# A change to a kernel

A Trainium2 kernel in raw Bass. Each change is traced through the code before it is run; then its result is given, and at the end why.

## The inputs

From the reference program:

~~~python
kernel_name = 'mk_decoder_preln_d1_seqx_r2_07b9dd'
~~~

The reference program's inputs, by name, type and shape:

~~~text
x: float32 [2, 2048, 512]
ctx_1024: float32 [2, 154, 512]
L0_attn_w_qkv: float32 [512, 1536]
L0_attn_proj_matrix: float32 [16, 32, 128]
L0_attn_w_out: float32 [512, 512]
L0_attn_b_out: float32 [512]
L0_xattn_Wq: float32 [512, 512]
L0_xattn_bq: float32 [512]
L0_xattn_Wk: float32 [512, 512]
L0_xattn_bk: float32 [512]
L0_xattn_Wv: float32 [512, 512]
L0_xattn_bv: float32 [512]
L0_xattn_Wo: float32 [512, 512]
L0_xattn_bo: float32 [512]
L0_ffn_router_w: float32 [512, 8]
L0_ffn_w_gate: float32 [8, 512, 256]
L0_ffn_w_up: float32 [8, 512, 256]
L0_ffn_w_down: float32 [8, 256, 512]
L0_ffn_ws_gate: float32 [512, 512]
L0_ffn_ws_up: float32 [512, 512]
L0_ffn_ws_down: float32 [512, 512]
~~~

## The kernel

This version passes the check below. Parts that the changes do not touch are left out, as marked.

~~~python
import itertools
from contextlib import ExitStack
import concourse.bass as bass
import numpy as np
from concourse import mybir
F32 = mybir.dt.float32
F32R = mybir.dt.float32r
BF16 = mybir.dt.bfloat16
ALU = mybir.AluOpType
ACT = mybir.ActivationFunctionType
AX = mybir.AxisListType
P = 128
HI, LO = 0, 1
PASSES = ((HI, HI), (HI, LO), (LO, HI))
D = 512
C = D // P
H = 16
HD = D // H
HG = P // HD
G = H // HG
F = 128
TB = 512
TT = TB // P
KEYS = 154
KREM = KEYS - P
KPAD = 32
CTXW = P + KPAD + P
# ... lines 28 to 30 left out
UNITS = E + 2
# ... lines 32 to 35 left out
QSLOTS = 8
# ... lines 37 to 44 left out
def x3_part(x3_dram, n):
    per = C * TB // X3_PART
    return x3_dram[n // per][:, n % per * X3_PART:(n % per + 1) * X3_PART]
def constants():
    ident = np.eye(P, dtype=np.float32)
# ... lines 50 to 56 stand in the diff
            spread[32 * quad[p] + g, g, p] = 1
    pick = (np.arange(P)[:, None] % HD == np.arange(E)).astype(np.float32)
# ... lines 59 to 65 stand in the diff
def decoder_kernel(nc, a, out):
    NB = a["x"].shape[0]
    BLK = a["x"].shape[1] // TB
    NBLK = NB * BLK
    x_blk = a["x"].rearrange("b (k t p) d -> (b k) p t d", t=TT, p=P)
    out_bat = out.rearrange("b (n p) d -> b p n d", p=P)
# ... lines 72 to 78 stand in the diff
    with ExitStack() as whole:
        ident = whole.enter_context(nc.sbuf_tensor("ident", [P, P], F32))
        half = whole.enter_context(nc.sbuf_tensor("half", [P, TT], F32))
        bk = whole.enter_context(nc.sbuf_tensor("bk", [P, C], F32))
        stage = whole.enter_context(nc.sbuf_tensor("stage", [P, 3 * C * D], F32))
        q_out = [whole.enter_context(nc.semaphore(f"q_out{n}")) for n in range(2)]
        xq_out = [whole.enter_context(nc.semaphore(f"xq_out{n}")) for n in range(2)]
        x2_out = [whole.enter_context(nc.semaphore(f"x2_out{n}")) for n in range(2)]
        x3_out = whole.enter_context(nc.semaphore("x3_out"))
        first = First()
        first.bk = bk
        with ExitStack() as places:
            def place(name, shape, dt=F32):
                return places.enter_context(nc.sbuf_tensor("first_" + name, shape, dt))
            place("skipped", [P, 2 * FT * D * 2])
            with nc.sbuf_tensor("first_keys", [P, H * (P + KPAD)], F32), nc.sbuf_tensor("first_ctx", [P, C, CTXW], F32) as ctx:
# ... lines 95 to 100 left out
        for name in ("ctx_in", "x_in", "const_in", "sum_set", "w_hi", "w_lo", "t_set"):
            first.sems[name] = whole.enter_context(nc.semaphore("first_" + name))
        with ExitStack() as linear:
            kv_w = linear.enter_context(nc.sbuf_tensor("kv_w", [P, NB, H, HD], F32))
            ks_w = linear.enter_context(nc.sbuf_tensor("ks_w", [P, NB, H, HD], F32))
            f_w = linear.enter_context(nc.sbuf_tensor("f_w", [3 * HD, H, F], F32R))
            qk3 = linear.enter_context(nc.sbuf_tensor("qk3", [3 * HD, H, TB], F32R))
            q_in = [linear.enter_context(nc.semaphore(f"li_q_in{g}")) for g in range(G)]
            with nc.sbuf_tensor("w_kv", [P, 2, 2, C, D], F32R) as w_kv:
                pass
            qp = linear.enter_context(nc.sbuf_tensor("qp", [P, QSLOTS, TB], F32))
            with nc.sbuf_tensor("qp_rest", [P, H - QSLOTS, TB], F32) as qp_rest:
                pass
            wq = linear.enter_context(nc.sbuf_tensor("wq", [P, 2, C, D], F32R))
# ... lines 115 to 123 stand in the diff
    def __init__(self):
        self.sems = {}
# ... lines 126 to 128 left out
def load_group(sp, q_dram, b, g, q3, landed):
    cols = slice(g * HG * TB, (g + 1) * HG * TB)
    for r, part in enumerate((HI, LO, HI)):
        sp.dma_start(q3[r * HD:(r + 1) * HD].bitcast(F32).rearrange("p h t -> p (h t)")[:, cols],
                     q_dram[b, part][:, cols]).then_inc(landed, 16)
def project(nc, a, NBLK, BLK, x_blk, q_dram, ident, f_w, k3, q_in, q_out, kv_w, ks_w, w_kv, first_heads, half,
            stage):
    NB = NBLK // BLK
    STEPS = G * TT
# ... lines 138 to 180 left out
    for key in itertools.chain(*LAST_STEPS):
# ... lines 182 to 184 left out
    JOBS = [(0, "T", t) for t in range(TT)]
# ... lines 186 to 190 left out
    for key in JOBS:
# ... lines 192 to 194 left out
    with ExitStack() as ctx:
        def sb(name, shape, dt=F32):
            return ctx.enter_context(nc.sbuf_tensor("pr_" + name, shape, dt))
        def sem(name):
            return ctx.enter_context(nc.semaphore("pr_" + name))
# ... lines 200 to 217 left out
        f_in, next_in, const_in, const_set = sem("f_in"), sem("next_in"), sem("const_in"), sem("const_set")
        zero_set = sem("zero_set")
# ... lines 220 to 225 left out
        def bank_of(key):
            return pj[POS[key] % BANKS]
# ... lines 228 to 237 left out
        with nc.Block() as block:
# ... lines 239 to 405 left out
                def norm(m, t):
                    dve.wait_ge(rstd_set, m + 1)
                    nc.vector.tensor_scalar(x[:, t], x[:, t], mv[:, t, 0:1], rstd[:, t:t + 1],
                                            ALU.subtract, ALU.mult).then_inc(xn_set, 1)
# ... lines 410 to 510 left out
            def _(pe):
                def bank_free(key):
                    n = POS[key] - BANKS
                    if n >= 0 and JOBS[n][1] == "V":
                        pe.wait_ge(act_read, ACT_AT[JOBS[n]])
                    elif n >= 0:
                        pe.wait_ge(dve_read, DVE_AT[JOBS[n]])
                def piece(key, lo, hi):
# ... lines 519 to 523 left out
                    for n in range(lo, hi):
# ... lines 525 to 534 left out
                        else:
                            c, (s, m) = n // 3, PASSES[n % 3]
                            g = key[2]
                            cols = slice(g * P, (g + 1) * P)
# ... lines 539 to 578 left out
                def kv(i, n):
# ... lines 580 to 584 left out
                    first, last = i % BLK == 0 and n == 0, i % BLK == BLK - 1 and t == TT - 1
# ... lines 586 to 617 left out
                            head(HG * (g - 1) + t)
                for t in range(TT):
# ... lines 620 to 637 stand in the diff
        m = {"XQ": i - 1, "ND": i + 1 if job[1] < G - 1 else i}.get(job[0], i)
        return m if 0 <= m < NBLK else None
    JOBS = []
    for i in range(-1, NBLK + 1):
        for s in range(SLOTS):
            for job in PLAN[s]:
                m = block_of(i, job)
                if job[0] != "ND" and m is not None and (len(job) == 2 or job[2] == 0):
                    JOBS.append((m, *job[:2]))
    POS = {key: n for n, key in enumerate(JOBS)}
    with ExitStack() as ctx:
        def sb(name, shape, dt=F32):
            return ctx.enter_context(nc.sbuf_tensor("li_" + name, shape, dt))
        def sem(name):
            return ctx.enter_context(nc.semaphore("li_" + name))
        wo = sb("wo", [P, 2, C, D], F32R)
# ... lines 654 to 661 stand in the diff
        den = sb("den", [P, 2, TB])
        xq = sb("xq", [P, 2, 2, TB], F32R)
# ... lines 664 to 668 left out
        pause = sb("pause", [P, 1])
        h_bank = [ctx.enter_context(nc.psum_tensor(f"li_h_bank{n}", [P, 512], F32)) for n in range(HBANKS)]
# ... lines 671 to 692 stand in the diff
            engine.wait_ge(num_full, n // HG + 1 if n < QSLOTS else (n + H - QSLOTS) // HG + 1)
        def turns(slot):
# ... lines 695 to 697 left out
        with nc.Block() as block:
            @block.sync
            def _(sp):
                def load_q(b, g):
                    sp.wait_ge(h_full, H * (b - 2) + HG * (g + 1))
                    if b == NBLK - 1 and g == 0:
                        for landed in q_out:
                            sp.wait_ge(landed, 16 * Q_DMAS * NBLK)
                    load_group(sp, q_dram, b, g, q3, q_in[g])
                def query_out(m, g):
# ... lines 708 to 720 stand in the diff
                        sp.wait_ge(o_taken, TT * (i + 1))
                        sp.dma_start(x1_dram[i], x[:].rearrange("p t d -> p (t d)")).then_inc(x1_out, 16)
                    if now and s == 7 and i + 1 < NBLK:
                        sp.wait_ge(x1_out, 16 * (i + 1))
                        sp.wait_ge(xn_set, TT * (i + 1))
                        sp.dma_start(x[:], x_blk[i + 1]).then_inc(x_in, 16)
                    if i == NBLK - 1 and s == 0:
                        sp.wait_ge(h_full, H * (NBLK - 1))
# ... lines 729 to 731 left out
                    if i == 0 and s == 7:
                        sp.wait_ge(wo_lo, 1)
                        sp.wait_ge(wq_lo, 1)
                        for n, name in enumerate(("WkT", "WvT", "WoT")):
                            sp.dma_start(staged(stage, n), a[name].rearrange("(c p) n -> p c n", p=P)).then_inc(next_in, 16)
                turns(slot)
                sp.wait_ge(next_in, 48)
                sp.wait_ge(scaled, 1)
                sp.wait_ge(x1_out, 16 * NBLK)
            @block.gpsimd
# ... lines 742 to 762 stand in the diff
                        pool.wait_ge(norm_hi, G * i + g + 1)
                        nc.gpsimd.tensor_tensor(u_att[:, LO, g], num[:, g], u_att[:, HI, g].bitcast(F32), ALU.subtract)\
                            .then_inc(norm_lo, 1)
# ... lines 766 to 772 left out
            def _(act):
                def take_num(b, g):
                    act.wait_ge(num_full, G * b + g + 1)
                    if b:
                        act.wait_ge(norm_lo, G * (b - 1) + g + 1)
                    nc.scalar.copy(num[:, g], p_num[:]).then_inc(num_taken, 1)
# ... lines 779 to 797 stand in the diff
                        act.wait_ge(xq_full, G * i)
                    elif t == 0:
                        for out in q_out:
                            act.wait_ge(out, 16 * Q_DMAS * NBLK)
                    act.wait_ge(t_full, TT * i + t + 1)
                    nc.scalar.copy(u_ln[:, HI, :, t * P:(t + 1) * P],
# ... lines 804 to 810 stand in the diff
                    nc.scalar.activation(xq[:, g % 2, HI], bank_of(m, "XQ", g)[:], ACT.Identity, bias=bq[:, g:g + 1])\
                        .then_inc(xq_hi, 1)
                def slot(i, s, ahead, now, behind):
                    if i == -1 and s == 0:
                        nc.scalar.copy(wo[:, HI], staged(stage, 1)).then_inc(wo_hi, 1)
                    for h in range(PER * s, PER * (s + 1) if ahead else 0):
# ... lines 817 to 824 stand in the diff
                            .then_inc(bent_set, 1)
                        act.wait_ge(bent_set, n + 1)
                        nc.scalar.activation(qp[:, n % QSLOTS], qp[:, n % QSLOTS], ACT.Exp, scale=-1.0)\
                            .then_inc(exp_set, 1)
                    if i == 0 and s == 3:
                        act.wait_ge(num_full, G)
                        nc.scalar.copy(wq[:, HI], staged(stage, 2)).then_inc(wq_hi, 1)
                    if now and s == 0:
# ... lines 833 to 855 stand in the diff
                    if (ahead or i == -1) and s == 7:
                        take_num(i + 1, 2)
                    if now and s == 7:
                        turned(i, 2)
                        turned(i, 3)
                turns(slot)
            @block.vector
            def _(dve):
# ... lines 864 to 874 stand in the diff
                    dve.wait_ge(o_full, n + 1)
                    nc.vector.tensor_tensor(x[:, t], x[:, t], bank_of(i, "O", t)[:], ALU.add).then_inc(o_taken, 1)
                    dve.wait_ge(o_taken, n + 1)
                    nc.vector.bn_stats(stats[:, t], x[:, t]).then_inc(stats_set, 1)
                    dve.wait_ge(stats_set, n + 1)
                    nc.vector.tensor_copy(pause[:], half[:, 0:1])
                    nc.vector.bn_aggr(mv[:, t], stats[:, t]).then_inc(aggr_set, 1)
                    dve.wait_ge(aggr_set, 2 * n + 1)
                    nc.vector.tensor_scalar(mv[:, t, 1:2], mv[:, t, 1:2], EPS, None, ALU.add).then_inc(aggr_set, 1)
                def norm(i, t):
                    n = TT * i + t
                    dve.wait_ge(rstd_set, n + 1)
                    if n >= 2:
                        dve.wait_ge(t_full, n - 1)
                    nc.vector.tensor_scalar(xn[:, t % 2], x[:, t], mv[:, t, 0:1], rstd[:, t:t + 1],
                                            ALU.subtract, ALU.mult).then_inc(xn_set, 1)
                def turned(i, t):
                    part = slice(t * P, (t + 1) * P)
                    dve.wait_ge(turn_hi, TT * i + t + 1)
                    nc.vector.tensor_tensor(u_ln[:, LO, :, part], bank_of(i, "T", t)[:].rearrange("p (c n) -> p c n", c=C),
                                            u_ln[:, HI, :, part].bitcast(F32), ALU.subtract).then_inc(turn_lo, 1)
# ... lines 896 to 900 left out
                def query(m, g):
                    dve.wait_ge(xq_hi, G * m + g + 1)
                    nc.vector.scalar_tensor_tensor(xq[:, g % 2, LO], bank_of(m, "XQ", g)[:], bq[:, g:g + 1],
                                                   xq[:, g % 2, HI].bitcast(F32), ALU.add, ALU.subtract)\
                        .then_inc(xq_taken, 1)
                def slot(i, s, ahead, now, behind):
# ... lines 907 to 922 stand in the diff
                    if s == 3 and behind:
# ... lines 924 to 943 stand in the diff
                            .then_inc(wo_lo, 1)
                    if i == 2 and s == 3:
                        dve.wait_ge(next_in, 48)
                        nc.vector.tensor_scalar(staged(stage, 0), staged(stage, 0), float(HD) ** -0.5, None, ALU.mult)\
                            .then_inc(scaled, 1)
                    if i == 0 and s == 3:
# ... lines 950 to 961 stand in the diff
                def bank_free(key):
                    n = POS[key] - BANKS
                    if n >= 0:
                        m, kind, index = JOBS[n]
                        pe.wait_ge(TAKEN[kind], 4 * m + index + 1)
                def head(b, h):
                    n = H * (b - 1) + h
                    if h % HG == 0:
                        pe.wait_ge(q_in[h // HG], 48 * (b + 1))
# ... lines 971 to 973 left out
                def attend_group(b, g):
# ... lines 975 to 980 left out
                    for j in range(HG):
                        mm = nc.tensor.matmul(p_den[j * HD:(j + 1) * HD, :], ks_w[:, b // BLK, HG * g + j], slot_of(j),
# ... lines 983 to 985 left out
                        pe.wait_ge(num_taken, n)
                    for j in range(HG):
# ... lines 988 to 1001 stand in the diff
                    if i == 0 and t == 0 and lo == 0:
                        pe.wait_ge(wo_lo, 1)
                    for n in range(lo, hi):
                        g, (s, m) = n // 3, PASSES[n % 3]
                        if t == 0 and n % 3 == 0:
                            pe.wait_ge(norm_lo, G * i + g + 1)
                        mm = nc.tensor.matmul(bank_of(i, "O", t)[:], u_att[:, s, g, t * P:(t + 1) * P], wo[:, m, g],
# ... lines 1009 to 1015 left out
                        mm = nc.tensor.transpose(bank_of(i, "T", t)[:, c * P:(c + 1) * P], xn[:, t % 2, c * P:(c + 1) * P],
                                                 ident[:])
                    mm.then_inc(t_full, 1)
                def queries(i, g, lo, hi):
# ... lines 1020 to 1027 left out
                        mm = nc.tensor.matmul(bank_of(i, "XQ", g)[:], wq[:, s, c, g * P:(g + 1) * P], u_ln[:, m, c],
                                              start=(n == 0), stop=(n == MM - 1))
                    if hi == MM:
                        mm.then_inc(xq_full, 1)
                def slot(i, s, ahead, now, behind):
                    for h in range(PER * s, PER * (s + 1) if ahead else 0):
                        head(i + 1, h)
                    for job in PLAN[s]:
# ... lines 1036 to 1042 stand in the diff
    if part == FT:
        return units[e][:, 2 * C * FE:UNIT]
    return units[e][:, 0:2 * C * FE].rearrange("p (c f n) -> p f c n", f=FT, n=P)[:, part]
def unit_slot(stage, part):
    return stage[:, part * X3_PART:(part + 1) * X3_PART]
def attend_cross(nc, a, NB, BLK, x1_dram, xq_dram, x2_dram, x3_dram, rec_dram, xq_out, x2_out, x3_out, ident, half, stage,
                 first):
    NBLK = NB * BLK
    N = G * NBLK
    QRING = 3
    K3 = 3 * HD
    KW = P + KPAD
    SU = HG + 1
    PIECES = [[(t, j) for j in range(3)] for t in range(TT)] + [[(t, 3) for t in range(3)], [(3, 3)]]
    MU = len(PIECES)
    SBANKS, TBANKS, BANKS = 3, 2, 2
    ON_ACT = (0, 3)
    ON_DVE = (1, 2, 4)
    O_LAG, T_LAG = 5, 6
    STEPS = range(-1, N + T_LAG)
# ... lines 1063 to 1070 left out
    JOBS = [("CK", 0, g) for g in range(G)] + [("CV", 0, n) for n in range(2)]
# ... lines 1072 to 1078 left out
    for key in JOBS:
        at = ACT_AT if key[0] in ("T", "R") else DVE_AT
        at[key] = len(at) + 1
    with ExitStack() as ctx:
        def sb(name, shape, dt=F32):
            return ctx.enter_context(nc.sbuf_tensor("cr_" + name, shape, dt))
        def sem(name):
            return ctx.enter_context(nc.semaphore("cr_" + name))
        wo = sb("wo", [P, 2, C, D], F32R)
        k_w = sb("k_w", [K3, NB, HG, G, KW], F32R)
        v_w = sb("v_w", [P, NB, D])
        v_rem = sb("v_rem", [P, NB, G, HG, HD])
        bias = sb("bias", [P, D])
# ... lines 1092 to 1103 stand in the diff
        bv = sb("bv", [P, D])
        den = sb("den", [P, 2, TT, H])
        top = sb("top", [P, 2, TT, HG])
        small = sb("small", [P, 2 * HG])
# ... lines 1108 to 1112 left out
        s_bank = [ctx.enter_context(nc.psum_tensor(f"cr_s_bank{n}", [P, 512], F32)) for n in range(SBANKS)]
        t_bank = [ctx.enter_context(nc.psum_tensor(f"cr_t_bank{n}", [P, 512], F32)) for n in range(TBANKS)]
        bank = [ctx.enter_context(nc.psum_tensor(f"cr_bank{n}", [P, 512], F32)) for n in range(BANKS)]
        p_num = ctx.enter_context(nc.psum_tensor("cr_p_num", [P, 512], F32))
        w_hi, w_lo, const_in, late_in, zero_set = sem("w_hi"), sem("w_lo"), sem("const_in"), sem("late_in"), sem("zero_set")
        next_in, ctx_in, bk_set = sem("next_in"), first.sems["ctx_in"], sem("bk_set")
        k_hi, v_set, k_in = sem("k_hi"), sem("v_set"), sem("k_in")
        x_in = [sem(f"x_in{n}") for n in range(2)]
        q_in = [sem(f"q_in{n}") for n in range(QRING)]
        filled, dve_read, act_read = sem("filled"), sem("dve_read"), sem("act_read")
# ... lines 1123 to 1129 stand in the diff
        rstd_set, xn_set = sem("rstd_set"), sem("xn_set")
        wk, wv, wo_raw = [staged(stage, n) for n in range(3)]
        K_COLS = 2 * G * KW
        rough = (num[:, 0].rearrange("p g t -> p (g t)"), stage[:, 2 * C * D:3 * C * D])
# ... lines 1134 to 1142 left out
        def bank_of(*key):
            return bank[POS[key] % BANKS]
# ... lines 1145 to 1153 left out
        with nc.Block() as block:
            @block.sync
            def _(sp):
                def load_q(n):
# ... lines 1158 to 1162 left out
                    src = xq_dram[n // G].rearrange("s (j d) (g t) -> s d g j t", j=HG, g=G)
# ... lines 1164 to 1184 left out
                def spread_rec(i):
                    sp.wait_ge(act_read, ACT_AT[("R", i)])
                    sp.dma_start(rec_dram[i], rec_row[:]).then_inc(row_out, 16)
                    sp.wait_ge(row_out, 16 * (i + 1))
                    if i:
                        sp.wait_ge(divided, TT * i)
                    rows = rec_dram[i].rearrange("(g j) t -> j g t", j=HG)
                    for j in range(HG):
                        sp.dma_start(rec[j * HD:(j + 1) * HD], rows[j:j + 1].broadcast_to([HD, G, TB])).then_inc(rec_in, 16)
# ... lines 1194 to 1208 left out
                        .then_inc(first.sems["const_in"], 16)
# ... lines 1210 to 1218 left out
                for n in STEPS:
# ... lines 1220 to 1231 left out
                    if live(n) and n % G == G - 1:
                        spread_rec(n // G)
                    if live(n - T_LAG) and (n - T_LAG) % TT == TT - 1:
# ... lines 1235 to 1242 stand in the diff
                    elif m >= TT:
                        pool.wait_ge(x_in[m % 2], 16 * (m // 2 - 1))
                    nc.gpsimd.tensor_tensor(x[:, m % TT], x[:, m % TT], bias[:], ALU.add).then_inc(xb_set, 1)
                def normalise(m):
                    i, cols = m // TT, tile_cols(m)
                    if m % TT == 0:
                        pool.wait_ge(num_taken, G * (i + 1))
                        pool.wait_ge(rec_in, 16 * HG * (i + 1))
                    nc.gpsimd.tensor_tensor(num[:, i % 2, :, cols], num[:, i % 2, :, cols], rec[:, :, cols], ALU.mult)\
                        .then_inc(divided, 1)
                def normalised_high(m):
                    i, cols = m // TT, tile_cols(m)
# ... lines 1255 to 1258 left out
                def normalised_low(m):
                    i, cols = m // TT, tile_cols(m)
# ... lines 1261 to 1267 left out
                def first_sums():
# ... lines 1269 to 1275 left out
                    nc.gpsimd.tensor_tensor(s2, s1, a11, ALU.subtract).then_inc(sum_set, 1)
                    pool.wait_ge(sum_set, 2)
                    nc.gpsimd.tensor_tensor(s4, a12, s2, ALU.subtract).then_inc(sum_set, 1)
                    nc.gpsimd.tensor_tensor(s3, a11, a21, ALU.subtract).then_inc(sum_set, 1)
                def first_low(js):
                    sources = first_sources()
                    for j in js:
                        pool.wait_ge(first.sems["w_hi"], j + 1)
                        nc.gpsimd.tensor_tensor(first.wg[:, 0, j, LO], sources[j], first.wg[:, 0, j, HI].bitcast(F32),
                                                ALU.subtract).then_inc(first.sems["w_lo"], 1)
# ... lines 1286 to 1291 stand in the diff
                        normalised_high(n - 4)
                        normalised_low(n - 4)
# ... lines 1294 to 1301 left out
            def _(act):
                def context(b, g):
                    if b == 0 and g == 0:
                        act.wait_ge(bk_set, 1)
                    act.wait_ge(filled, POS[("CK", b, g)] + 1)
                    nc.scalar.activation(k_nat[b][:, HI, g], bank_of("CK", b, g)[:, 0:KW], ACT.Identity,
# ... lines 1308 to 1320 stand in the diff
                    last.then_inc(s_read, 1)
                def turned_weights(n, j):
                    if n >= 2:
                        act.wait_ge(num_full, n - 1)
                    act.wait_ge(t_full, SU * n + j + 1)
                    nc.scalar.copy(ring[:, n % 2, j], t_bank[(SU * n + j) % TBANKS][:]).then_inc(t_act, 1)
                def rec_out(i):
                    act.wait_ge(filled, POS[("R", i)] + 1)
                    if i:
                        act.wait_ge(row_out, 16 * i)
                    nc.scalar.copy(rec_row[:], bank_of("R", i)[0:H, :]).then_inc(act_read, 1)
                def turned(m):
                    if m % TT == 0 and m:
                        act.wait_ge(x3_out, 16 * (m // TT))
                    act.wait_ge(filled, POS[("T", m)] + 1)
                    nc.scalar.copy(x3[:, :, tile_cols(m)], bank_of("T", m)[:].rearrange("p (c n) -> p c n", c=C))\
                        .then_inc(act_read, 1)
# ... lines 1338 to 1344 left out
                for n in range(-1, N):
                    ahead, now = live(n + 1), live(n)
# ... lines 1347 to 1390 left out
            def _(dve):
# ... lines 1392 to 1439 left out
                def add_out(m):
                    dve.wait_ge(xb_set, m + 1)
                    dve.wait_ge(filled, POS[("O", m)] + 1)
                    nc.vector.tensor_tensor(x[:, m % TT], x[:, m % TT], bank_of("O", m)[:], ALU.add).then_inc(dve_read, 1)
# ... lines 1444 to 1452 left out
                def norm(m):
                    t = m % TT
                    dve.wait_ge(rstd_set, m + 1)
                    if m >= 2:
                        dve.wait_ge(filled, POS[("T", m - 2)] + 1)
                    nc.vector.tensor_scalar(xn[:, m % 2], x[:, t], mv[:, t, 0:1], rstd[:, t:t + 1],
                                            ALU.subtract, ALU.mult).then_inc(xn_set, 1)
# ... lines 1460 to 1509 left out
                def divide(t):
                    cols, at = slice(t * P, (t + 1) * P), (NBLK - 1) % 2
# ... lines 1512 to 1516 left out
                def divided_low(t):
                    cols = slice(t * P, (t + 1) * P)
# ... lines 1519 to 1536 left out
            def _(pe):
                def bank_free(*key):
                    n = POS[key] - BANKS
                    if n >= 0 and JOBS[n] in ACT_AT:
                        pe.wait_ge(act_read, ACT_AT[JOBS[n]])
                    elif n >= 0:
                        pe.wait_ge(dve_read, DVE_AT[JOBS[n]])
# ... lines 1544 to 1557 left out
                def scores(n, v):
# ... lines 1559 to 1565 left out
                    for k, (t, j) in enumerate(PIECES[v]):
                        mm = nc.tensor.matmul(s_bank[at % SBANKS][:, k * KEYS:(k + 1) * KEYS],
                                              q3[:, n % QRING, j, t * P:(t + 1) * P],
                                              k_w[:, n // G // BLK, j, n % G, 0:KEYS],
                                              start=True, stop=True, skip_group_check=True)
                    mm.then_inc(s_full, 1)
                def turn_weights(n, j):
                    at = SU * n + j
                    if at >= TBANKS:
# ... lines 1575 to 1584 stand in the diff
                    i, g = n // G, n % G
                    if g == 0 and i % BLK == 0:
                        pe.wait_ge(v_set, 2 * (i // BLK + 1))
# ... lines 1588 to 1597 left out
                def rests(n):
# ... lines 1599 to 1608 left out
                        mm = nc.tensor.transpose(bank_of("R", i)[:, t * P:(t + 1) * P], rec_tok[:, t], ident[:])
                    mm.then_inc(filled, 1)
                def out_proj(m, lo, hi):
# ... lines 1612 to 1621 left out
                        mm = nc.tensor.matmul(bank_of("O", m)[:], u[:, s, g, tile_cols(m)], wo[:, w, g],
                                              start=(n == 0), stop=(n == 3 * G - 1))
# ... lines 1624 to 1629 left out
                        mm = nc.tensor.transpose(bank_of("T", m)[:, c * P:(c + 1) * P], xn[:, m % 2, c * P:(c + 1) * P],
                                                 ident[:])
# ... lines 1632 to 1636 left out
                for n in STEPS:
                    ahead, now, out = live(n + 1), live(n), live(n - O_LAG)
# ... lines 1639 to 1674 left out
def experts(nc, a, NB, BLK, x2_dram, x3_dram, w_dram, x2_out, x3_out, out_bat, ident,
            stage, first):
    HALVES = NB * BLK // 2
    STEPS = HALVES * UNITS
# ... lines 1679 to 1685 left out
    JOBS = [("LG", 0, 0), ("LG", 0, 1)]
# ... lines 1687 to 1696 left out
    with ExitStack() as ctx:
        def sb(name, shape, dt=F32):
            return ctx.enter_context(nc.sbuf_tensor("ex_" + name, shape, dt))
        def sem(name):
            return ctx.enter_context(nc.semaphore("ex_" + name))
# ... lines 1702 to 1728 left out
        x_in, const_in, sum_set, w_hi, w_lo, t_set = [first.sems[name] for name in ("x_in", "const_in", "sum_set", "w_hi",
                                                                                   "w_lo", "t_set")]
# ... lines 1731 to 1752 left out
        def bank_of(*key):
            return pd[POS[key] % 2]
        with nc.Block() as block:
# ... lines 1756 to 2155 left out
            def _(pe):
                def bank_free(*key):
                    if POS[key] >= 2:
                        pe.wait_ge(d_taken, POS[key] - 1)
# ... lines 2160 to 2234 left out
def kernel(**inputs):
    import concourse.bacc as bacc
    from concourse.bass_utils import run_bass_kernel_spmd
    f = {k.removeprefix("L0_"): np.asarray(v) for k, v in inputs.items()}
    proj = f["attn_proj_matrix"]
    features = np.zeros((P, G, HG, F), np.float32)
    for h in range(H):
        g, j = h // HG, h % HG
# ... lines 2243 to 2249 stand in the diff
    ups = list(f["ffn_w_up"]) + np.split(f["ffn_ws_up"], 2, axis=1)
    downs = list(f["ffn_w_down"]) + np.split(f["ffn_ws_down"], 2, axis=0)
    units = [np.concatenate([chunks(g), chunks(u), chunks(d)], 1) for g, u, d in zip(gates, ups, downs)]
    router = np.zeros((D, P), np.float32)
# ... lines 2254 to 2272 left out
~~~

## The check

Each version is built for the chip and then run in the instruction-level simulator with its race detector on. The run must end, and the outputs must be finite and agree with the reference within bounds. A version can fail by a data race, a semaphore race, a deadlock, NaN or inf, wrong values, a read of memory that it has not written, or a refusal by the build. The simulator fills memory that was never written with NaN and refuses most reads of bytes that still belong to an earlier tile.

## Change 1, to the kernel above

~~~diff
--- before.py
+++ after.py
@@ -50,7 +50,7 @@
     quad = np.arange(P) // HD
     key = np.arange(P) % HD
     mask = (quad[:, None] == np.arange(HG)).astype(np.float32)
-    mask_keys = (np.arange(P)[:, None] % HG == np.arange(HG)) * (np.arange(P) // HG < KREM)[:, None]
+    mask_keys = mask * (key < KREM)[:, None]
     spread = np.zeros((P, G, P), np.float32)
     for g in range(G):
         for p in range(P):
@@ -59,7 +59,7 @@
     lower = np.zeros((P, E, E), np.float32)
     for e in range(E):
         lower[:, e, :e] = 1
-    small = np.concatenate([mask, mask_keys], 1).astype(np.float32)
+    small = np.concatenate([mask, mask_keys], 1)
     return {
         "ident": ident, "small": small, "spread": spread.reshape(P, -1), "lower": lower.reshape(P, -1), "pick": pick,
     }
@@ -72,7 +72,7 @@
     x2_dram = nc.dram_tensor("x2_scratch", [NBLK, P, TT * D], F32).ap()
     q_dram = nc.dram_tensor("q_scratch", [NBLK, 2, HD, H * TB], F32).ap()
     x1_dram = nc.dram_tensor("x1_scratch", [NBLK, P, TT * D], F32).ap()
-    rec_dram = nc.dram_tensor("rec_scratch", [NBLK, H, TB], F32).ap()
+    rec_dram = nc.dram_tensor("rec_scratch", [2, NBLK, H, TB], F32).ap()
     xq_dram = nc.dram_tensor("xq_scratch", [NBLK, 2, P, C * TB], F32).ap()
     x3_dram = nc.dram_tensor("x3_scratch", [NBLK, P, C * TB], F32).ap()
     w_dram = nc.dram_tensor("w_scratch", [UNITS, FT, P, 7, 2, 2 * P], F32).ap()
@@ -115,9 +115,9 @@
             def first_heads(h):
                 return qp[:, h] if h < QSLOTS else qp_rest[:, h - QSLOTS]
             project(nc, a, NBLK, BLK, x_blk, q_dram, ident, f_w, qk3, q_in, q_out, kv_w, ks_w, w_kv, first_heads, half, stage)
-            attend_linear(nc, a, NBLK, BLK, x_blk, q_dram, x1_dram, xq_dram, ident, f_w, qk3, q_in, q_out, xq_out, kv_w, ks_w, qp,
+            attend_linear(nc, a, NBLK, BLK, x_blk, q_dram, x1_dram, xq_dram, rec_dram[0], ident, f_w, qk3, q_in, q_out, xq_out, kv_w, ks_w, qp,
                           first_heads, wq, half, stage, first)
-        attend_cross(nc, a, NB, BLK, x1_dram, xq_dram, x2_dram, x3_dram, rec_dram, xq_out, x2_out, x3_out, ident, half, stage,
+        attend_cross(nc, a, NB, BLK, x1_dram, xq_dram, x2_dram, x3_dram, rec_dram[1], xq_out, x2_out, x3_out, ident, half, stage,
                      first)
         experts(nc, a, NB, BLK, x2_dram, x3_dram, w_dram, x2_out, x3_out, out_bat, ident, stage, first)
 class First:
@@ -620,18 +620,18 @@
                     head(HG * (G - 1) + t)
                     piece((1, "KS"), HG * t, HG * (t + 1))
                 piece((1, "KV"), 0, length((1, "KV")))
-def attend_linear(nc, a, NBLK, BLK, x_blk, q_dram, x1_dram, xq_dram, ident, f_w, q3, q_in, q_out, xq_out, kv_w, ks_w, qp,
+def attend_linear(nc, a, NBLK, BLK, x_blk, q_dram, x1_dram, xq_dram, rec_dram, ident, f_w, q3, q_in, q_out, xq_out, kv_w, ks_w, qp,
                   first_heads, wq, half, stage, first):
     SLOTS, PER, HBANKS, BANKS = 8, 2, 3, 3
     MM = C * len(PASSES)
     PLAN = {
         0: [("ND", 3), ("XQ", 0, 0, 12)],
         1: [("XQ", 1, 0, 12)],
-        2: [("R", 0), ("R", 1), ("R", 2), ("R", 3), ("XQ", 2, 0, 12)],
-        3: [("ND", 0), ("O", 0, 0, 12)],
-        4: [("O", 1, 0, 12), ("O", 2, 0, 6)],
-        5: [("ND", 1), ("O", 2, 6, 12), ("O", 3, 0, 12)],
-        6: [("XQ", 3, 0, 12), ("T", 0), ("T", 1)],
+        2: [("XQ", 2, 0, 12)],
+        3: [("ND", 0), ("XQ", 3, 0, 12)],
+        4: [("O", 0, 0, 12), ("O", 1, 0, 6)],
+        5: [("ND", 1), ("O", 1, 6, 12), ("O", 2, 0, 12)],
+        6: [("O", 3, 0, 12), ("T", 0), ("T", 1)],
         7: [("ND", 2), ("T", 2), ("T", 3)],
     }
     def block_of(i, job):
@@ -654,8 +654,7 @@
         u_att = sb("u_att", [P, 2, C, TB], F32R)
         num = sb("num", [P, G, TB])
         u_ln = sb("u_ln", [P, 2, C, TB], F32R)
-        spread = sb("spread", [P, G, P], F32R)
-        rec = sb("rec", [P, 2, TB], F32R)
+        rec = sb("rec", [P, G, TB])
         bias = sb("bias", [P, D])
         x = sb("x", [P, TT, D])
         xn = sb("xn", [P, 2, D])
@@ -671,22 +670,21 @@
         bank = [ctx.enter_context(nc.psum_tensor(f"li_bank{n}", [P, 512], F32)) for n in range(BANKS)]
         p_num = ctx.enter_context(nc.psum_tensor("li_p_num", [P, 512], F32))
         p_den = ctx.enter_context(nc.psum_tensor("li_p_den", [P, 512], F32))
-        const_in, next_in, spread_set, scaled = sem("const_in"), sem("next_in"), sem("spread_set"), sem("scaled")
+        const_in, next_in, scaled = sem("const_in"), sem("next_in"), sem("scaled")
         wo_hi, wo_lo, wq_hi, wq_lo = sem("wo_hi"), sem("wo_lo"), sem("wq_hi"), sem("wq_lo")
         x_in, x1_out = sem("x_in"), sem("x1_out")
         h_full, bent_set, exp_set, qp_set = sem("h_full"), sem("bent_set"), sem("exp_set"), sem("qp_set")
         tiny_set = sem("tiny_set")
         den_full, den_set, recip_set = sem("den_full"), sem("den_set"), sem("recip_set")
-        rec_hi, rec_set = sem("rec_hi"), sem("rec_set")
+        row_out, rec_in = sem("row_out"), sem("rec_in")
         num_full, num_taken = sem("num_full"), sem("num_taken")
-        r_full, r_taken, norm_hi, norm_lo = sem("r_full"), sem("r_taken"), sem("norm_hi"), sem("norm_lo")
+        divided, norm_hi, norm_lo = sem("divided"), sem("norm_hi"), sem("norm_lo")
         o_full, o_taken, t_full, turn_hi, turn_lo = (sem("o_full"), sem("o_taken"), sem("t_full"), sem("turn_hi"),
                                                      sem("turn_lo"))
         xq_full, xq_hi, xq_taken = sem("xq_full"), sem("xq_hi"), sem("xq_taken")
         xb_set, stats_set, aggr_set = sem("xb_set"), sem("stats_set"), sem("aggr_set")
         rstd_set, xn_set = sem("rstd_set"), sem("xn_set")
-        TAKEN = {"XQ": xq_taken, "R": r_taken, "O": o_taken, "T": turn_lo}
-        spread_raw = den[:, 0].rearrange("p (g n) -> p g n", g=G)
+        TAKEN = {"XQ": xq_taken, "O": o_taken, "T": turn_lo}
         def bank_of(i, kind, n):
             return bank[POS[(i, kind, n)] % BANKS]
         def slot_free(engine, n):
@@ -708,13 +706,24 @@
                     sp.wait_ge(xq_taken, G * m + g + 1)
                     sp.dma_start(xq_dram[m].rearrange("s p n -> p s n")[:, :, g * TB:(g + 1) * TB],
                                  xq[:, g % 2].bitcast(F32)).then_inc(xq_out[g % 2], 16)
-                sp.dma_start(spread_raw.rearrange("p g n -> p (g n)"), a["spread"]).then_inc(const_in, 16)
                 sp.dma_start(bq[:], a["bqT"]).then_inc(const_in, 16)
                 sp.dma_start(bias[:], a["b_out"].broadcast_to([P, D])).then_inc(const_in, 16)
                 sp.dma_start(x[:], x_blk[0]).then_inc(x_in, 16)
+                def spread_rec(i):
+                    sp.wait_ge(recip_set, 2 * (i + 1))
+                    for j in range(HG):
+                        sp.dma_start(rec_dram[i, j * G:(j + 1) * G], den[j * HD:j * HD + G, 1]).then_inc(row_out, 16)
+                    sp.wait_ge(row_out, 16 * HG * (i + 1))
+                    if i:
+                        sp.wait_ge(divided, G * i)
+                    rows = rec_dram[i].rearrange("(j g) t -> j g t", j=HG)
+                    for j in range(HG):
+                        sp.dma_start(rec[j * HD:(j + 1) * HD], rows[j:j + 1].broadcast_to([HD, G, TB])).then_inc(rec_in, 16)
                 def slot(i, s, ahead, now, behind):
-                    if behind and s in (1, 2, 3, 7):
-                        query_out(i - 1, (1, 2, 3, 7).index(s))
+                    if now and s == 1:
+                        spread_rec(i)
+                    if behind and s in (1, 2, 3, 4):
+                        query_out(i - 1, s - 1)
                     if i >= 0 and i + 2 < NBLK and s in (2, 4, 6, 7):
                         load_q(i + 2, (2, 4, 6, 7).index(s))
                     if now and s == 6:
@@ -742,21 +751,12 @@
             def _(pool):
                 nc.gpsimd.memset(tiny[:], 1e-8).then_inc(tiny_set, 1)
                 pool.wait_ge(tiny_set, 1)
-                pool.wait_ge(const_in, 48)
+                pool.wait_ge(const_in, 32)
                 def add_bias(i, t):
                     if t == 0:
                         pool.wait_ge(x_in, 16 * (i + 1))
                     nc.gpsimd.tensor_tensor(x[:, t], x[:, t], bias[:], ALU.add).then_inc(xb_set, 1)
-                def reciprocal_low(i, n):
-                    cols = slice(n * TB // 2, (n + 1) * TB // 2)
-                    pool.wait_ge(rec_hi, 2 * i + n + 1)
-                    nc.gpsimd.tensor_tensor(rec[:, LO, cols], den[:, 1, cols], rec[:, HI, cols].bitcast(F32),
-                                            ALU.subtract).then_inc(rec_set, 1)
                 for i in range(NBLK):
-                    if i == 0:
-                        pool.wait_ge(spread_set, 1)
-                    reciprocal_low(i, 0)
-                    reciprocal_low(i, 1)
                     add_bias(i, 0)
                     add_bias(i, 1)
                     for g in range(G):
@@ -779,19 +779,14 @@
                 def take_den(i):
                     if i == 0:
                         act.wait_ge(tiny_set, 1)
-                        act.wait_ge(spread_set, 1)
                     act.wait_ge(den_full, G * (i + 1))
                     if i:
-                        act.wait_ge(rec_set, 2 * i)
+                        act.wait_ge(recip_set, 2 * i)
                     nc.scalar.activation(den[:, 0], p_den[:], ACT.Identity, bias=tiny[:]).then_inc(den_set, 1)
-                def reciprocal_high(i, n):
-                    cols = slice(n * TB // 2, (n + 1) * TB // 2)
-                    act.wait_ge(recip_set, 2 * i + n + 1)
-                    nc.scalar.copy(rec[:, HI, cols], den[:, 1, cols]).then_inc(rec_hi, 1)
                 def normalised(i, g):
                     if g == 0:
                         act.wait_ge(o_full, TT * i) if i else None
-                    act.wait_ge(r_taken, G * i + g + 1)
+                    act.wait_ge(divided, G * i + g + 1)
                     nc.scalar.copy(u_att[:, HI, g], num[:, g]).then_inc(norm_hi, 1)
                 def turned(i, t):
                     if t == 0 and i:
@@ -804,7 +799,7 @@
                                    bank_of(i, "T", t)[:].rearrange("p (c n) -> p c n", c=C)).then_inc(turn_hi, 1)
                 def query(m, g):
                     if m == 0 and g == 0:
-                        act.wait_ge(const_in, 48)
+                        act.wait_ge(const_in, 32)
                     if m or g >= 2:
                         act.wait_ge(xq_out[g % 2], 16 * (2 * m + g // 2))
                     act.wait_ge(xq_full, G * m + g + 1)
@@ -817,8 +812,6 @@
                         n = H * i + h
                         if now and s == 0 and h == 1:
                             take_den(i)
-                        if now and s == 1 and h == PER + 1:
-                            reciprocal_high(i, 1)
                         slot_free(act, n)
                         act.wait_ge(h_full, n + 1)
                         nc.scalar.activation(qp[:, n % QSLOTS], h_bank[n % HBANKS][:], ACT.Relu, scale=-1.0)\
@@ -833,23 +826,19 @@
                         if not ahead:
                             take_den(i)
                         take_num(i, G - 1)
-                    if now and s == 0:
-                        reciprocal_high(i, 0)
                     if behind and s == 0:
                         query(i - 1, 0)
-                    if now and s == 1 and not ahead:
-                        reciprocal_high(i, 1)
                     if behind and s == 1:
                         query(i - 1, 1)
-                    if now and s == 2:
+                    if behind and s == 2:
+                        query(i - 1, 2)
+                    if behind and s == 3:
+                        query(i - 1, 3)
+                    if now and s == 3:
                         for g in range(G):
                             normalised(i, g)
-                    if behind and s == 2:
-                        query(i - 1, 2)
                     if (ahead or i == -1) and s in (3, 5):
                         take_num(i + 1, (s - 3) // 2)
-                    if behind and s == 6:
-                        query(i - 1, 3)
                     if now and s == 6:
                         turned(i, 0)
                         turned(i, 1)
@@ -864,11 +853,13 @@
                 def reciprocal(i, n):
                     cols = slice(n * TB // 2, (n + 1) * TB // 2)
                     dve.wait_ge(den_set, i + 1)
+                    if i:
+                        dve.wait_ge(row_out, 16 * HG * i)
                     nc.vector.reciprocal(den[:, 1, cols], den[:, 0, cols]).then_inc(recip_set, 1)
                 def normalise(i, g):
                     dve.wait_ge(num_taken, G * i + g + 1)
-                    dve.wait_ge(r_full, G * i + g + 1)
-                    nc.vector.tensor_tensor(num[:, g], num[:, g], bank_of(i, "R", g)[:], ALU.mult).then_inc(r_taken, 1)
+                    dve.wait_ge(rec_in, 16 * HG * (i + 1))
+                    nc.vector.tensor_tensor(num[:, g], num[:, g], rec[:, g], ALU.mult).then_inc(divided, 1)
                 def add_out(i, t):
                     n = TT * i + t
                     dve.wait_ge(xb_set, n + 1)
@@ -907,16 +898,13 @@
                     first, second = [(lambda h=h: head(i + 1, h)) if ahead else (lambda: None)
                                      for h in range(PER * s, PER * (s + 1))]
                     if i == -1 and s == SLOTS - 1:
-                        dve.wait_ge(const_in, 48)
-                        nc.vector.tensor_copy(spread[:], spread_raw).then_inc(spread_set, 1)
+                        dve.wait_ge(const_in, 32)
                     if s == 1 and now:
                         reciprocal(i, 1)
                     if s == 6 and now:
-                        add_out(i, 3)
+                        add_out(i, 2)
                     if s == 2 and behind:
                         query(i - 1, 1)
-                    if s == 2 and now:
-                        normalise(i, 0)
                     first()
                     if s == 1 and behind:
                         query(i - 1, 0)
@@ -924,20 +912,24 @@
                         query(i - 1, 2)
                     if s == 0 and now:
                         reciprocal(i, 0)
-                    if s == 2 and now:
+                    if s == 3 and now:
+                        normalise(i, 0)
                         normalise(i, 1)
+                    if s == 4 and behind:
+                        query(i - 1, 3)
+                    if s == 6 and now:
+                        norm(i, 1)
+                    second()
+                    if s == 3 and now:
                         normalise(i, 2)
+                        normalise(i, 3)
                     if s == 4 and now:
                         add_out(i, 0)
+                    if s == 5 and now:
+                        add_out(i, 1)
+                        norm(i, 0)
                     if s == 6 and now:
                         norm(i, 2)
-                    if s == 6 and behind:
-                        query(i - 1, 3)
-                    second()
-                    if s == 2 and now:
-                        normalise(i, 3)
-                    if s == 6 and now:
-                        norm(i, 3)
                     if i == -1 and s == 0:
                         dve.wait_ge(wo_hi, 1)
                         nc.vector.tensor_tensor(wo[:, LO], staged(stage, 1), wo[:, HI].bitcast(F32), ALU.subtract)\
@@ -950,12 +942,14 @@
                         dve.wait_ge(wq_hi, 1)
                         nc.vector.tensor_tensor(wq[:, LO], staged(stage, 2), wq[:, HI].bitcast(F32), ALU.subtract)\
                             .then_inc(wq_lo, 1)
-                    if s in (4, 5) and now:
-                        add_out(i, s - 3)
-                        norm(i, s - 4)
-                    if s in (6, 7) and now:
-                        turned(i, 2 * s - 12)
-                        turned(i, 2 * s - 11)
+                    if s == 6 and now:
+                        add_out(i, 3)
+                        turned(i, 0)
+                        turned(i, 1)
+                        norm(i, 3)
+                    if s == 7 and now:
+                        turned(i, 2)
+                        turned(i, 3)
                 turns(slot)
             @block.tensor
             def _(pe):
@@ -988,14 +982,6 @@
                         mm = nc.tensor.matmul(p_num[j * HD:(j + 1) * HD, :], kv_w[:, b // BLK, HG * g + j], slot_of(j),
                                               start=True, stop=True, skip_group_check=True)
                     mm.then_inc(num_full, 1)
-                def spread_out(i, g):
-                    bank_free((i, "R", g))
-                    if g == 0:
-                        pe.wait_ge(rec_set, 2 * (i + 1))
-                    for s in (HI, LO):
-                        mm = nc.tensor.matmul(bank_of(i, "R", g)[:], spread[:, g], rec[:, s], start=(s == HI),
-                                              stop=(s == LO))
-                    mm.then_inc(r_full, 1)
                 def out_proj(i, t, lo, hi):
                     if lo == 0:
                         bank_free((i, "O", t))
@@ -1036,7 +1022,7 @@
                         m = block_of(i, job)
                         if m is None:
                             continue
-                        {"XQ": queries, "ND": attend_group, "R": spread_out, "O": out_proj, "T": transposes}[job[0]](
+                        {"XQ": queries, "ND": attend_group, "O": out_proj, "T": transposes}[job[0]](
                             m, *job[1:])
                 turns(slot)
 def unit_part(units, e, part):
@@ -1092,12 +1078,13 @@
         xn = sb("xn", [P, 2, D])
         q3 = sb("q3", [K3, QRING, HG, TB], F32R)
         u = sb("u", [P, 2, C, TB], F32R)
-        prob = sb("prob", [P, 2, TT, KW, HG])
+        prob = sb("prob", [P, 2, TT, HG, KEYS])
         ring = sb("ring", [P, 2, SU, TB])
         num = sb("num", [P, 2, G, TB])
         x = sb("x", [P, TT, D])
         x3 = sb("x3", [P, C, TB])
         rec = sb("rec", [P, G, TB])
+        rest_w = sb("rests", [P, TT, HG, KPAD])
         rec_tok = sb("rec_tok", [P, TT, P])
         rec_row = sb("rec_row", [H, TB])
         ctx_t = sb("ctx_t", [P, C, CTXW])
@@ -1123,7 +1110,7 @@
         s_full, top_set, s_read = sem("s_full"), sem("top_set"), sem("s_read")
         t_full, t_act, t_dve = sem("t_full"), sem("t_act"), sem("t_dve")
         num_full, num_taken = sem("num_full"), sem("num_taken")
-        rec_set, row_out, rec_in = sem("rec_set"), sem("row_out"), sem("rec_in")
+        rec_set, row_out, rec_in, rests_set = sem("rec_set"), sem("row_out"), sem("rec_in"), sem("rests_set")
         divided, norm_hi, norm_lo = sem("divided"), sem("norm_hi"), sem("norm_lo")
         last_divided, last_hi, last_lo = sem("last_divided"), sem("last_hi"), sem("last_lo")
         xb_set, moment_set = sem("xb_set"), sem("moment_set")
@@ -1235,8 +1222,15 @@
                         store_x3((n - T_LAG) // TT)
             @block.gpsimd
             def _(pool):
-                nc.gpsimd.memset(prob[:], 0.0).then_inc(zero_set, 1)
+                nc.gpsimd.memset(rest_w[:], 0.0).then_inc(zero_set, 1)
                 nc.gpsimd.memset(rec_tok[:], 0.0).then_inc(zero_set, 1)
+                def place_rests(n):
+                    if n == 0:
+                        pool.wait_ge(zero_set, 1)
+                    else:
+                        pool.wait_ge(t_full, SU * n)
+                    pool.wait_ge(s_read, MU * (n + 1))
+                    nc.gpsimd.tensor_copy(rest_w[:, :, :, 0:KREM], prob[:, n % 2, :, :, P:KEYS]).then_inc(rests_set, 1)
                 def add_bias(m):
                     if m == 0:
                         pool.wait_ge(late_in, 32)
@@ -1286,6 +1280,7 @@
                 for n in range(N):
                     if live(n - T_LAG):
                         reciprocal_std(n - T_LAG)
+                    place_rests(n)
                     if live(n - 4):
                         normalise(n - 4)
                         add_bias(n - 4)
@@ -1308,13 +1303,11 @@
                                          bias=bk[:, g:g + 1]).then_inc(k_hi, 1)
                 def weights(n, v):
                     i, g = n // G, n % G
-                    if n == 0 and v == 0:
-                        act.wait_ge(zero_set, 1)
                     if n >= 2 and v == 0:
                         act.wait_ge(t_full, SU * (n - 1))
                     act.wait_ge(top_set, MU * n + v + 1)
                     for at, (t, j) in enumerate(PIECES[v]):
-                        last = nc.scalar.activation(prob[:, n % 2, t, 0:KEYS, j],
+                        last = nc.scalar.activation(prob[:, n % 2, t, j, 0:KEYS],
                                                     s_bank[(MU * n + v) % SBANKS][:, at * KEYS:(at + 1) * KEYS], ACT.Exp,
                                                     bias=top[:, n % 2, t, j:j + 1],
                                                     accum_out=den[:, i % 2, t, g * HG + j:g * HG + j + 1])
@@ -1575,10 +1568,12 @@
                         pe.wait_ge(*t_taken((at - TBANKS) // SU, (at - TBANKS) % SU))
                     if j == 0:
                         pe.wait_ge(s_read, MU * n + TT)
-                    elif j >= HG - 1:
+                    elif j == HG - 1:
                         pe.wait_ge(s_read, MU * (n + 1))
+                    elif j == HG:
+                        pe.wait_ge(rests_set, n + 1)
                     for t in range(TT):
-                        src = prob[:, n % 2, t, 0:P, j] if j < HG else prob[:, n % 2, t, P:KW].rearrange("p k j -> p (k j)")
+                        src = prob[:, n % 2, t, j, 0:P] if j < HG else rest_w[:, t].rearrange("p j k -> p (j k)")
                         mm = nc.tensor.transpose(t_bank[at % TBANKS][:, t * P:(t + 1) * P], src, ident[:])
                     mm.then_inc(t_full, 1)
                 def heads(n):
@@ -2243,7 +2238,7 @@
         features[j * HD:(j + 1) * HD, g, j] = proj[h]
     ctx = f["ctx_1024"].transpose(0, 2, 1)
     rest = np.concatenate([ctx[:, :, P:], np.repeat(ctx[:, :, -1:], KPAD - KREM, 2)], 2)
-    ctx_t = np.concatenate([ctx[:, :, :P], rest, np.repeat(rest, HG, 2)], 2)
+    ctx_t = np.concatenate([ctx[:, :, :P], rest, rest, rest, rest, rest], 2)
     def chunks(w):
         return w.reshape(-1, P, w.shape[1]).transpose(1, 0, 2).reshape(P, -1)
     gates = list(f["ffn_w_gate"]) + np.split(f["ffn_ws_gate"], 2, axis=1)
~~~

### Trace

1. Hunks in order.
 - `mask_keys` becomes `mask * (key < KREM)[:, None]`, and `small` loses its `astype`.
 - `rec_dram` gains a leading 2; `[0]` goes to `attend_linear`, `[1]` to `attend_cross`.
 - Linear `PLAN`: the R jobs go, XQ 3 moves to slot 3, and the O jobs move to slots 4 to 6.
 - Linear SBUF: `spread` goes and `rec` is [P, G, TB]. Semaphores `row_out`, `rec_in`, `divided` replace the rec and r ones.
 - SP: the spread load goes, `spread_rec` arrives, `query_out` runs in slots 1 to 4.
 - Pool, ACT, DVE: `const_in` 32, reciprocal splitting removed, slots reordered. PE: `spread_out` removed.
 - Cross: `prob` is [P, 2, TT, HG, KEYS]. New `rest_w`, `rests_set`, `place_rests`; the transpose sources change.
 - Host `ctx_t`: four copies of `rest`.

2. Constants. KREM = 26, KPAD = 32. `rest` has 26+6 columns, so `ctx_t` is 128+32+4·32 = 288 = CTXW. Column 32j+k of the last part is key k. The mask keeps j = p//32 and p%32 < 26. `rest_w[:, t]` viewed as `(j k)` transposes to row 32j+k, the same order. float32 times bool stays float32. Consistent.

3. Denominator layout. The old constant `spread[32 * quad[p] + g, g, p] = 1` says that den row 32j+g belongs to head (g, j). The store sends `den[j * HD:j * HD + G, 1]`, [4, 512], to rows 4j..4j+3. The load views `(j g) t` and broadcasts row j to 32 partitions, giving `rec[32j+d, g, t]`. `normalise` multiplies `num[:, g]` by `rec[:, g]`. The values match the old product, and the four j loads cover all 128 partitions.

4. Is the DRAM round trip ordered? The Trainium skill's DMA page says that a dependent DMA must wait for the first one's full completion count. `spread_rec(i)` waits `recip_set` 2(i+1), issues four stores, and waits `row_out` 64(i+1): 64, 128, and so on. That is the full sum, so mixed partial counts cannot meet it. DVE waits `rec_in` 64(i+1). The next loads wait `divided` G·(i+1), which follows that DVE wait, so the counts of two blocks never mix.

5. Overwrites of den. `take_den(i)` writes half 0 after `recip_set` 2i, when both earlier reciprocals are done. `reciprocal(i, n)` writes half 1 after `row_out` 64i, when the earlier stores have read it. ACT's `tiny_set` wait stays. The `spread_set` wait guarded only `spread_raw`, which is gone.

6. `const_in` has two increments left, `bq` and `bias`, and the three printed waits say 32. No printed 48 on it remains (the 48s are on `next_in` and `q_in`).

7. Bank ring of 3 in the linear part. One turn's order is XQ0..3 (of i-1), O0..3, T0..3. O1's second piece has `job[2]` = 6 and adds no entry.
 - XQ0 waits for T1 of i-1 (DVE slot 6); XQ1 for T2, XQ2 for T3 (slot 7).
 - XQ3 in slot 3 waits for XQ0 (DVE slot 1). O0 waits for XQ1 (slot 2), O1 for XQ2 (slot 3), O2 in slot 5 for XQ3 (slot 4).
 - O3 in slot 6 waits for O0 (slot 4), T0 for O1 (slot 5), T1 for O2 (start of slot 6). T2 waits for O3 (end of slot 6), T3 for T0.
 Each taker is earlier or reachable.

8. Slot 6 as a cycle? DVE: `add_out(i, 2)`, head, `norm(i, 1)`, head, `norm(i, 2)`, `add_out(i, 3)`, `turned` 0 and 1, `norm(i, 3)`. PE: heads, O3, T0, T1. `norm(i, 2)` waits `t_full` 4i+1, so T0; T0 needs O3 issued and norm 0, made in slot 5. T1 needs norm 1, before that wait. `turned(i, 1)` needs ACT, whose heads precede it. `norm(i, 3)` needs T1. No cycle. Pool's rstd lines are left out; `add_out` order 0..3 still feeds their counts in order.

9. Slot 3. ACT runs `query(i-1, 3)`, then four `normalised`, then `take_num(i+1, 0)`, which waits `norm_lo` 4i+1. Pool makes that from `norm_hi`, issued just before. DVE's second head before `normalise(i, 2)` needs ACT heads 6 and 7, already issued. XQ3 follows ND0, which needs `num_taken` 4(i+1), given in slot 0. Open.

10. xq and SP. ACT `query(m, 2)` waits `xq_out[0]` 16(2m+1). That store follows `spread_rec(i)` in SP slot 1, which needs `reciprocal(i, 1)` at the start of DVE slot 1 and `divided` 4i from the block before. Neither needs ACT slot 2. Query 3 waits for the slot 2 store. u_ln is rewritten after `xq_full` 4i, which includes XQ3.

11. Aliases in the linear part. Everything through `u_ln` keeps its address, `rec` begins where `spread` did, and later tiles shift up 2 KiB. ACT's `q_out` wait in `turned` suggests that project's outgoing q tile lies under a late tile. Project's tensors are left out, so den moving over the first 2 KiB of the old xq cannot be tested.

12. Cross `prob`. Is any byte read unwritten now that its memset is gone? PIECES covers all 16 (t, j) with 154 columns. Reads are `0:P` and `P:KEYS`, all written. Pad columns 26..31 come from the `rest_w` memset; `zero_set` 1 orders the first copy after it.

13. `place_rests(n)` waits `s_read` 6(n+1), all pieces of n, and for n ≥ 1 `t_full` 5n, the j = 4 transpose of n-1, its last reader. PE's j = 4 waits `rests_set` n+1. ACT's `weights(n+2)` waits `t_full` 5(n+1), which lies behind that transpose and so behind the Pool read. PE j = 0..2 need four pieces, which `MU * n + TT` gives; j = 3 waits for all six. The Pool copy is SBUF to SBUF with three free dims of equal shape, legal for that engine.

14. Deadlock through Pool? `place_rests(n)` sits behind `reciprocal_std(n-6)`, which needs O(n-6), done in PE step n-1. It also sits behind `normalise(n-5)` in the previous trip. For m = 4i, `rec_in` needs R(i), whose step is in left-out lines, as is DVE's step order. The printed lags show no cycle.

15. Space in cross, taking NB = 2 (3 would overflow the old version). Whole: 25120. Then wo 16384, k_w 20480, v_w and v_rem 8192, bias 2048, xn 4096, q3 24576, u 16384, ring 20480, num 16384, x, x3 and rec 24576, rec_tok and rec_row 4096, ctx_t 4608, bv 2048, den, top and small 672. With old `prob` 20480 this is 210624. New `prob` is 19712 and `rest_w` 2048: 211904. The SBUF page leaves about 208 KiB, about 212,800. The about 900 bytes left must hold tiles from left-out lines; stats, mv and rstd take about 144. It fits unless a larger one hides there. Linear grows 2048, to about 199200.

16. Moved cross tiles. Those before `prob` stay; ring to rec move down 768 bytes, and later ones up 1280. `first` tiles prefetched during cross may lie under them; those waits are left out.

17. Weighing. The riskiest new access is the Pool read of `prob` with the write of `rest_w`, closed by `pool.wait_ge(t_full, SU * n)` and `pe.wait_ge(rests_set, n + 1)`. The DRAM bounce is closed by the full `row_out` count. What remains is unseen: aliasing of shifted tiles, the narrow space margin, and Pool's new wait against DVE's order. No fault was found, so a pass is expected.

Verdict before the run: it passes the check (chance of passing: 83 in 100).

### Result

The version read memory that it had not written, or went out of bounds.

~~~text
RuntimeError: Attempt to read data for sbuf tensor li_xq (id: 50) accessed memory that's potentially conflicting with
  - cr_rests (line 1070, 
~~~

## Trying a fix

The message says that a read of `li_xq` met bytes of `cr_rests`; its line 1070 is the `sb` helper in `attend_cross`, and the rest is cut. With NB = 2, and offsets counted after the 25120 shared bytes, `li_xq` spans 165888 to 174080 and `rest_w` spans 173312 to 175360, over the last 768 bytes of `xq[:, 1, LO]`. The late reader is the store of `query_out` for g = 3 of the last block. SP ends the linear part waiting for `x1_out`, never for `xq_out`, and Pool then runs `memset(rest_w[:], 0.0)` with no wait. The new tile and memset set it off: the old `prob` memset lay below `li_xq`, and the old `rec_tok` began at 174080. Pool needs both full `xq_out` counts. Waiting at the memset covers `rec_tok` too and keeps the layout.

~~~diff
--- before.py
+++ after.py
@@ -1223,4 +1223,6 @@
             @block.gpsimd
             def _(pool):
+                for landed in xq_out:
+                    pool.wait_ge(landed, 32 * NBLK)
                 nc.gpsimd.memset(rest_w[:], 0.0).then_inc(zero_set, 1)
                 nc.gpsimd.memset(rec_tok[:], 0.0).then_inc(zero_set, 1)
~~~

Each block stores g = 0, 2 on one `xq_out` semaphore and g = 1, 3 on the other, so 32 * NBLK is each full total, reached only when every store has landed. All stores are issued in the linear part and need nothing from cross, so no cycle forms. The patch takes no space. The risk is a second fault behind this one: shifted cross tiles against `first` tiles, or Pool's `place_rests` against DVE's left-out order. Chance of passing: 72 in 100.

The patched version passed the check.

The run confirms that waiting for all `xq_out` stores before Pool's first memset clears the report; the patched version was not run on a chip. It cures the fault. "The new tile and memset set it off" is incomplete: the growth of `rec` in the linear part also moved the end of `xq` from 172032 to 174080, and without that shift `rest_w`, which begins at 173312, would not have touched it. The overlap lies in slot 1, so the `xq_out[0]` wait is more than `rest_w` needs. SP's tail beside `x1_out` was another place.

## Why change 1 failed

The rule that decides the case is that, against a compute engine's write, an outgoing DMA holds its source bytes until its full completion count, or that of a later DMA on the same queue and SDMA engines, has arrived. It comes from the Trainium skill's DMA page. For a DMA issued by SP, the end of a part does not supply that count by itself: an engine's first write of the reused bytes must be ordered behind it, as by a wait in SP's tail or on the writer.

Before the change only addresses protected these lines. The kernel lacked the same wait, but `xq` then ended at 172032, between the two tiles that Pool cleared at the start of the cross part.

A chip could be harmed as well: zeros might reach the low part of the last queries in DRAM (not run).

The trace in hindsight. No step visited the end of `attend_linear` against the first writes of `attend_cross`. Step 10 checked `xq` only against its reuse inside the linear part. Step 12 took the memset of `rest_w` only as the writer of the pad columns and did not ask what had occupied those bytes. Step 16 noted that tiles moved, but considered only the `first` tiles. Step 17 then named the `prob` read as the riskiest access and called the aliasing of shifted tiles unseen, which is false for `xq` and `rest_w`: the sizes of both and of all the tiles before them are printed.

Step 15 already had the sizes of the cross tiles, and those of the linear tiles are printed. Run as offsets for both parts, they show the overlap, and the printed SP tail shows which wait is absent.

Step 9 ended on "Open" without a closing line; the patched version ran to its end without a deadlock there.

To carry over. When a change adds, moves or resizes SBUF tiles in either of two phases that share addresses, compute the byte ranges that the later phase writes against the earlier phase's tiles. For any that an outgoing DMA reads, find what orders the write behind that DMA's full count, such as a wait for it.
